# A change to a kernel

A Trainium2 kernel in Tile. Each change is traced through the code before it is run; then its result is given, and at the end why.

## The inputs

From the reference program:

~~~python
kernel_name = 'mk_conv_preact_d2_conv_nchw64_07db83'
~~~

The reference program's inputs, by name, type and shape:

~~~text
x: float32 [4, 64, 256, 256]
L0_conv_w_in: float32 [510, 64]
L0_conv_w_dw: float32 [170, 1, 3, 3]
L0_conv_fft_weight: float32 [170, 1, 1, 8, 5]
L0_conv_w_out: float32 [64, 170]
L1_conv_ln1_g: float32 [2, 64]
L1_conv_ln1_b: float32 [2, 64]
L1_conv_lam_re: float32 [2, 64]
L1_conv_lam_im: float32 [2, 64]
L1_conv_B_re: float32 [2, 64, 64]
L1_conv_B_im: float32 [2, 64, 64]
L1_conv_C_re: float32 [2, 64, 128]
L1_conv_C_im: float32 [2, 64, 128]
L1_conv_D: float32 [2, 64]
L1_conv_log_step: float32 [2, 64]
L1_conv_ln2_g: float32 [2, 64]
L1_conv_ln2_b: float32 [2, 64]
L1_conv_ff_enc: float32 [2, 64, 64]
L1_conv_ff_dec: float32 [2, 64, 64]
L1_conv_fusion_w: float32 [64, 128]
L1_conv_fusion_b: float32 [64]
~~~

## The kernel

This version passes the check below. Parts that the changes do not touch are left out, as marked.

~~~python
import math
from contextlib import ExitStack
import numpy as np
import concourse.bass as bass
import concourse.tile as tile
from concourse import mybir
from concourse._compat import with_exitstack
F32 = mybir.dt.float32
I32 = mybir.dt.int32
AF = mybir.ActivationFunctionType
ALU = mybir.AluOpType
PSUM = bass.MemoryType.PSUM
DRAM = bass.MemoryType.DRAM
C = 64
HID = 170
S = 256
P = 128
GROUPS = (64, 64, 42)
LN_EPS = 1e-5
GN_EPS = 1e-5
R0 = 8
NS0 = S // R0
R1 = 16
NS1 = S // R1
NCH = S * S // 16
SEG = 512
NSEG = NCH // SEG
def _layout(parts):
    at, n = {}, 0
    for name, width in parts:
        at[name] = (n, width)
        n += width
    return at, n
CONST_AT, CONST_N = _layout(
    [("ident", 128), ("swap", 128), ("nswap", 128), ("cen", 128), ("gm", 128), ("q2t", 128),
     ("qi2", 128), ("selt", 128), ("on2", 2), ("sgn", 1)]
)
W0_AT, W0_N = _layout([("gw", 384), ("ow", 384), ("wfr", 340), ("fwt", 170)])
PRM = ("lre", "lim", "lst", "d", "g1", "b1", "g2", "b2")
W1_AT, W1_N = _layout(
    [("bst", 64), ("bsw", 64), ("cf1", 64), ("cf2", 64), ("cb1", 64), ("cb2", 64),
     ("enc", 128), ("dec", 64), ("ft", 64)] + [(n, 1) for n in PRM] + [("fb", 1)]
)
def _constants():
    out = np.zeros((P, CONST_N), np.float64)
    def put(name, a):
        o, w = CONST_AT[name]
        out[: a.shape[0], o : o + w] = a
    eye = np.eye(P)
    swap = np.roll(eye, C, axis=0)
    put("ident", eye)
    put("swap", swap)
    put("nswap", -swap)
    put("cen", eye - np.kron(np.eye(2), np.full((C, C), 1.0 / C)))
    pair = np.kron(np.eye(C // 2), np.ones((2, 2)))
    put("gm", np.kron(np.ones((2, 2)), pair) / 4.0)
    put("on2", np.kron(np.eye(2), np.full((C, 1), 1.0 / C)))
    put("sgn", np.concatenate([-np.ones((C, 1)), np.ones((C, 1))]))
    r, c = np.meshgrid(np.arange(8), np.arange(8), indexing="ij")
    q, sel = [], []
    for k1 in range(8):
        for k2 in range(5):
            own = k1 in (0, 4) and k2 in (0, 4)
            if k2 in (0, 4) and k1 > 4:
                continue
            w = np.zeros(40)
            w[k1 * 5 + k2] += 0.5
            w[((8 - k1) % 8 if k2 in (0, 4) else k1) * 5 + k2] += 0.5
            ang = 2 * np.pi * (k1 * r + k2 * c) / 8
            q.append(np.cos(ang).ravel() / 8 * (1 if own else math.sqrt(2)))
            sel.append(w)
            if not own:
                q.append(np.sin(ang).ravel() / 8 * math.sqrt(2))
                sel.append(w)
    q, sel = np.array(q), np.array(sel)
    assert q.shape == (64, 64) and np.allclose(q @ q.T, np.eye(64))
    q = q.reshape(64, 8, 8)
    q2t = np.zeros((8, 2, 8, 2, 64))
    for pc in range(2):
        q2t[:, pc, :, pc, :] = q.transpose(1, 2, 0)
    q2t = q2t.reshape(128, 128)
    put("q2t", q2t)
    qi2 = q2t.reshape(4, 2, 16, 128).transpose(3, 1, 0, 2)
    put("qi2", qi2.reshape(128, 128))
    put("selt", np.concatenate([sel, sel]).T)
    return out.astype(np.float32)
@with_exitstack
def tile_kernel(ctx: ExitStack, tc: tile.TileContext, x, cst, w0, winp, wdwp, w1, out):
    nc = tc.nc
    nb = x.shape[0]
    def new(pool, shape, tag, bufs=None, dt=F32):
        return pool.tile(shape, dt, tag=tag, name=tag, **({} if bufs is None else {"bufs": bufs}))
    cpool = ctx.enter_context(tc.tile_pool(name="const", bufs=1))
    dpool = ctx.enter_context(tc.tile_pool(name="scratch", bufs=1, space=DRAM))
    gpool = ctx.enter_context(tc.tile_pool(name="gn", bufs=2))
    ct = new(cpool, [P, CONST_N], "ct")
    nc.sync.dma_start(out=ct, in_=cst)
    def con(name):
        o, w = CONST_AT[name]
        return ct[:, o : o + w]
    ident, swap, nswap = con("ident"), con("swap"), con("nswap")
    mhalf = new(cpool, [P, 32], "mhalf")
    nc.vector.memset(mhalf, -0.5)
    x1d = [new(dpool, [C, S, S], f"x1d{b}") for b in range(nb)]
    moments2 = [new(cpool, [P, 2], f"mv2_{b}") for b in range(nb)]
    def group_norm(mv, psum, tag, keep):
        ps = new(psum, [P, 512], tag)
        nc.tensor.matmul(ps[:, 0:1], lhsT=con("gm"), rhs=mv[:, 0:1], start=True, stop=True)
        nm = new(gpool, [P, 1], f"nm{keep}")
        nc.vector.tensor_scalar(nm, ps[:, 0:1], -1.0, None, ALU.mult)
        dev = new(gpool, [P, 1], "dev")
        nc.vector.tensor_tensor(dev, mv[:, 0:1], nm, ALU.add)
        var = new(gpool, [P, 1], "var")
        nc.vector.scalar_tensor_tensor(var, dev, dev, mv[:, 1:2], ALU.mult, ALU.add)
        ps2 = new(psum, [P, 512], tag)
        nc.tensor.matmul(ps2[:, 0:1], lhsT=con("gm"), rhs=var, start=True, stop=True)
        ve = new(gpool, [P, 1], "ve")
        nc.vector.tensor_scalar(ve, ps2[:, 0:1], GN_EPS, None, ALU.add)
        rs = new(gpool, [P, 1], f"rs{keep}")
        nc.gpsimd.tensor_tensor(rs, ve, mhalf[:, 0:1], ALU.pow)
        return nm, rs
    def normalise(o, i, nm, rs):
        nc.gpsimd.tensor_scalar(o, i, nm, rs, ALU.add, ALU.mult)
    with ExitStack() as l0:
        wp = l0.enter_context(tc.tile_pool(name="w0", bufs=1))
        ld = l0.enter_context(tc.tile_pool(name="ld0", bufs=2))
        wk = l0.enter_context(tc.tile_pool(name="wk0", bufs=2))
        pp = l0.enter_context(tc.tile_pool(name="ps0", bufs=2, space=PSUM))
        w0t = new(wp, [P, W0_N], "w0t")
        nc.sync.dma_start(out=w0t, in_=w0)
        def wt0(name):
            o, w = W0_AT[name]
            return w0t[:, o : o + w]
        gw = wt0("gw").rearrange("p (g m) -> p g m", g=3)
        ow = wt0("ow").rearrange("p (g m) -> p g m", g=3)
        sw = new(wp, [P, 18, P], "sw")
        with tc.tile_pool(name="prep0", bufs=1) as prep:
            dw = new(prep, [P, 18 * P], "dw")
            nc.sync.dma_start(out=sw.rearrange("p a b -> p (a b)"), in_=winp)
            nc.sync.dma_start(out=dw, in_=wdwp)
            nc.vector.tensor_tensor(sw.rearrange("p a b -> p (a b)"), sw.rearrange("p a b -> p (a b)"), dw, ALU.mult)
        wsp = new(wp, [P, 2, HID], "wsp")
        ps = new(pp, [P, 512], "f1", 1)
        nc.tensor.matmul(ps[:, :HID], lhsT=con("selt")[0:40, :], rhs=wt0("fwt")[0:40, :], start=True, stop=True)
        for k in range(2):
            nc.vector.tensor_copy(wsp[:, k, :], ps[:, :HID])
        def stat_chunk(b, s, stats):
            t = new(ld, [P, 4 * S], "sx", 3)
            for h in range(2):
                nc.sync.dma_start(
                    out=t[h * C : (h + 1) * C, :].rearrange("p (r w) -> p r w", r=4),
                    in_=x[b, :, h * 128 + s * 4 : h * 128 + s * 4 + 4, :],
                )
            for h in range(2):
                nc.vector.bn_stats(stats[:, 2 * s + h, :], t[:, h * 512 : (h + 1) * 512])
        out_stats = {}
        def load(b, s, nm, rs):
            if s == 0:
                out_stats[b] = new(wk, [P, 2 * NS0, 6], "stats2")
            r0 = s * R0
            er = new(ld, [P, 4, S], "er")
            pr = new(ld, [P, R0, 128], "pr")
            at = new(ld, [P, 5, S + 2], "at")
            for k in range(2):
                h = slice(k * C, (k + 1) * C)
                nc.sync.dma_start(out=pr[h], in_=x[b, :, r0 : r0 + R0, k * 128 : (k + 1) * 128])
            for k in range(2):
                h = slice(k * C, (k + 1) * C)
                lo = 1 if (s == 0 and k == 0) else 0
                hi = 4 if (s == NS0 - 1 and k == 1) else 5
                f = r0 - 1 + k + 2 * lo
                nc.sync.dma_start(out=at[h, lo:hi, 1 : S + 1], in_=x[b, :, f : f + 2 * (hi - lo) - 1 : 2, :])
                nc.sync.dma_start(out=er[h], in_=x[b, :, r0 + k : r0 + R0 : 2, :])
            pn = new(wk, [P, 8, R0, 16], "pn")
            normalise(pn, pr.rearrange("p r (j c) -> p j r c", c=16), nm, rs)
            nc.gpsimd.memset(at[:, :, 0 : S + 2 : S + 1], 0.0)
            lo, hi = (1 if s == 0 else 0), (4 if s == NS0 - 1 else 5)
            normalise(at[:, lo:hi, 1 : S + 1], at[:, lo:hi, 1 : S + 1], nm, rs)
            if s == 0:
                nc.gpsimd.memset(at[0:C, 0, 1 : S + 1], 0.0)
                normalise(at[C:P, 0, 1 : S + 1], at[C:P, 0, 1 : S + 1], nm[C:P], rs[C:P])
            if s == NS0 - 1:
                nc.gpsimd.memset(at[C:P, 4, 1 : S + 1], 0.0)
                normalise(at[0:C, 4, 1 : S + 1], at[0:C, 4, 1 : S + 1], nm[0:C], rs[0:C])
            en = new(wk, [P, 4, S], "en")
            normalise(en, er, nm, rs)
            hw = new(wk, [P, 8, 2, HID], "hw")
            return {"er": er, "at": at, "pn": pn, "en": en, "hw": hw, "b": b, "s": s, "stats2": out_stats[b]}
        def spec1(t, j):
            ps = new(pp, [P, 512], "f1", 1)
            nc.tensor.matmul(ps[:, : 2 * HID], lhsT=t["pn"][:, j].rearrange("p r c -> p (r c)"), rhs=wt0("wfr"), start=True, stop=True)
            hs = new(wk, [P, 2 * HID], "hs", 3)
            nc.scalar.copy(hs, ps[:, : 2 * HID])
            t["hs", j] = hs
        def spec2(t, j):
            ps = new(pp, [P, 512], "f2", 1)
            nc.tensor.matmul(ps[:, : 2 * HID], lhsT=con("q2t"), rhs=t.pop(("hs", j)), start=True, stop=True)
            nc.vector.tensor_tensor(
                t["hw"][:, j], ps[:, : 2 * HID].rearrange("p (k c) -> p k c", k=2), wsp, ALU.mult
            )
        def spectral(t):
            for j in range(8):
                spec1(t, j)
                if j:
                    spec2(t, j - 1)
                yield
            spec2(t, 7)
            yield
        def conv(t, half, g):
            c0 = half * 128
            ps = new(pp, [P, 4, 128], "sp")
            def tap(side, dx, first=False, last=False):
                nc.tensor.matmul(
                    ps, lhsT=sw[:, (g * 2 + side) * 3 + dx, :],
                    rhs=t["at"][:, side : side + 4, c0 + dx : c0 + dx + 128], start=first, stop=last,
                )
            tap(0, 0, first=True)
            n = GROUPS[g]
            for j in range(8):
                for o in range(2):
                    nc.tensor.matmul(
                        ps[o * C : o * C + n, :, j * 16 : (j + 1) * 16],
                        lhsT=t["hw"][:, j, half, g * C : g * C + n],
                        rhs=con("qi2")[:, o * C : (o + 1) * C].rearrange("p (m c) -> p m c", m=4),
                        start=False, stop=False,
                    )
            for side, dx in ((0, 1), (0, 2), (1, 0), (1, 1)):
                tap(side, dx)
            tap(1, 2, last=True)
            pg = new(pp, [P, 4, 128], "gate")
            nc.tensor.matmul(pg, lhsT=gw[:, g, :], rhs=t["en"][:, :, c0 : c0 + 128], start=True, stop=True)
            ge = new(wk, [P, 4, 128], "ge")
            nc.scalar.activation(ge, pg, AF.Gelu)
            fu = new(wk, [P, 4, 128], "fu")
            nc.vector.tensor_tensor(fu, ps, ge, ALU.mult)
            t["fu", half, g] = fu
        def project(t, half, g):
            if g == 0:
                t["po"] = new(pp, [P, 4, 128], "po")
            po = t["po"]
            nc.tensor.matmul(po, lhsT=ow[:, g, :], rhs=t.pop(("fu", half, g)), start=(g == 0), stop=(g == 2))
            if g < 2:
                return
            if half == 0:
                t["x1"] = new(wk, [P, 4, S], "x1")
            c0 = half * 128
            o = t["x1"][:, :, c0 : c0 + 128]
            nc.vector.tensor_tensor(o, po, t["er"][:, :, c0 : c0 + 128], ALU.add)
            nc.vector.bn_stats(t["stats2"][:, 2 * t["s"] + half, :], o)
            if half == 1:
                if t["s"] == NS0 - 1:
                    moments(moments2[t["b"]], t["stats2"])
                r0 = t["s"] * R0
                for k in range(2):
                    nc.sync.dma_start(
                        out=x1d[t["b"]][:, r0 + k : r0 + R0 : 2, :], in_=t["x1"][k * C : (k + 1) * C]
                    )
        def moments(mv, stats):
            nc.vector.bn_aggr(mv, stats.rearrange("p a b -> p (a b)"))
            return mv
        stats1 = new(wk, [P, 2 * NS0, 6], "stats1")
        for s in range(NS0):
            stat_chunk(0, s, stats1)
        norm = group_norm(moments(new(gpool, [P, 2], "mv"), stats1), pp, "gate", "1")
        cur = load(0, 0, *norm)
        for _ in spectral(cur):
            pass
        lag = None
        nxt_stats = None
        for b in range(nb):
            for s in range(NS0):
                if b + 1 < nb:
                    if s == 0:
                        nxt_stats = new(wk, [P, 2 * NS0, 6], "stats1")
                    stat_chunk(b + 1, s, nxt_stats)
                if s + 1 < NS0:
                    nxt = load(b, s + 1, *norm)
                elif b + 1 < nb:
                    norm = group_norm(moments(new(gpool, [P, 2], "mv"), nxt_stats), pp, "gate", "1")
                    nxt = load(b + 1, 0, *norm)
                else:
                    nxt = None
                steps = spectral(nxt) if nxt is not None else iter(())
                for half in range(2):
                    for g in range(3):
                        conv(cur, half, g)
                        if lag is not None:
                            project(*lag)
                        lag = (cur, half, g)
                        for _ in range(1 if g else 2):
                            next(steps, None)
                for _ in steps:
                    pass
                cur = nxt
        project(*lag)
    NA, NB = (16, 8), (33, 25)
    wda = [new(dpool, [P, NA[d] * P], f"wda{d}") for d in range(2)]
    wdb = [new(dpool, [P, NB[d] * P], f"wdb{d}") for d in range(2)]
    fxd = [new(dpool, [NS1, 2, P, 8 * S], f"fxd{b}") for b in range(nb)]
    prm = [new(cpool, [P, 9], f"prm{d}") for d in range(2)]
    decay = [new(cpool, [P, 1], f"decay{d}") for d in range(2)]
# ... lines 302 to 306 left out
    TS, TT, STT = nc.vector.tensor_scalar, nc.vector.tensor_tensor, nc.vector.scalar_tensor_tensor
    MAGIC = 12582912.0
    def par(d, name):
        k = (PRM + ("fb",)).index(name)
        return prm[d][:, k : k + 1]
    with ExitStack() as l1w:
        sp = l1w.enter_context(tc.tile_pool(name="prep1", bufs=1))
        pp = l1w.enter_context(tc.tile_pool(name="psw", bufs=4, space=PSUM))
        n_tmp = [0]
        def tmp(n=1, dt=F32):
            n_tmp[0] += 1
            return new(sp, [P, n], f"tmp{n_tmp[0]}", None, dt)
        def exp(v):
            a, n, r, p = tmp(), tmp(), tmp(), tmp()
# ... lines 321 to 337 left out
        def sincos(v):
# ... lines 339 to 342 left out
            rest = 2 * math.pi - 6.28125
            mid = float(np.float32(round(rest * 2**21) / 2**21))
            STT(r, n, -mid, r, ALU.mult, ALU.add)
            STT(r, n, -(rest - mid), r, ALU.mult, ALU.add)
# ... lines 347 to 353 left out
        def cmul(o_r, o_i, a_r, a_i, b_r, b_i):
            n = a_r.shape[-1]
            u, v = new(sp, [P, 256], "cm_u"), new(sp, [P, 256], "cm_v")
            TS(u[:, :n], a_i, b_i, None, ALU.mult)
            TS(v[:, :n], a_i, b_r, None, ALU.mult)
            STT(o_r, a_r, b_r, u[:, :n], ALU.mult, ALU.subtract)
            STT(o_i, a_r, b_i, v[:, :n], ALU.mult, ALU.add)
        def mul(a, b):
            o = tmp()
            TT(o, a, b, ALU.mult)
            return o
# ... lines 365 to 367 left out
        for d in range(2):
            wt = new(sp, [P, W1_N], "w1t")
            nc.sync.dma_start(out=wt, in_=w1[d])
            def w(name):
                o, n = W1_AT[name]
                return wt[:, o : o + n]
# ... lines 374 to 383 left out
            TT(step[d], mag, mag, ALU.mult)
            pr, pi = new(sp, [P, 17], "pr"), new(sp, [P, 17], "pi")
            nc.vector.memset(pr[:, 0:1], 1.0)
            nc.vector.memset(pi[:, 0:1], 0.0)
            nc.vector.tensor_copy(pr[:, 1:2], lbr)
            nc.vector.tensor_copy(pi[:, 1:2], lbi)
            for n in (1, 2, 4, 8):
                o = slice(n + 1, 2 * n + 1)
                cmul(pr[:, o], pi[:, o], pr[:, 1 : n + 1], pi[:, 1 : n + 1], pr[:, n : n + 1], pi[:, n : n + 1])
            nr, den, di = tmp(), mul(lre, lre), tmp()
            TS(nr, lbr, -1.0, None, ALU.add)
# ... lines 395 to 400 left out
            qr, qi = mul(qr, di), mul(qi, di)
            wr, wi = new(sp, [P, 17], "wr"), new(sp, [P, 17], "wi")
            cmul(wr, wi, pr, pi, qr, qi)
            def cols(tag):
                return new(sp, [P, 8], tag + "r"), new(sp, [P, 8], tag + "i")
            er, ei = new(sp, [P, 9], "pher"), new(sp, [P, 9], "phei")
            nc.vector.memset(er[:, 0:1], 1.0)
            nc.vector.memset(ei[:, 0:1], 0.0)
            cmul(er[:, 1:2], ei[:, 1:2], cs, sn, cs, sn)
            for n in (1, 2, 4):
                o = slice(n + 1, 2 * n + 1)
                cmul(er[:, o], ei[:, o], er[:, 1 : n + 1], ei[:, 1 : n + 1], er[:, n : n + 1], ei[:, n : n + 1])
            (e1r, e1i), (e2r, e2i), (ar, ai), (br, bi) = cols("ea"), cols("eb"), cols("ca"), cols("cb")
            cmul(e1r, e1i, er[:, 0:8], ei[:, 0:8], lbr, lbi)
            cmul(e2r, e2i, e1r, e1i, lbr, lbi)
            eneg = new(sp, [P, 8], "eneg")
            TS(eneg, ei[:, 1:9], -1.0, None, ALU.mult)
            cmul(ar, ai, er[:, 1:9], eneg, qr, qi)
            cmul(br, bi, ar, ai, lbr, lbi)
            (sr, si_), (dr, di_) = cols("su"), cols("di")
            for o, w_, op in ((sr, wr, ALU.add), (si_, wi, ALU.add), (dr, wr, ALU.subtract), (di_, wi, ALU.subtract)):
                TT(o, w_[:, 15:7:-1], w_[:, 0:8], op)
                TS(o, o, 0.5, None, ALU.mult)
# ... lines 424 to 433 left out
            ur, ui = r, i
            turns = new(sp, [P, 2, SEG], "turns")
            co, si = turns[:, 0], turns[:, 1]
            nc.vector.memset(co[:, 0:1], 1.0)
            nc.vector.memset(si[:, 0:1], 0.0)
            n = 1
            while n < SEG:
# ... lines 441 to 444 left out
                n *= 2
            TS(si, si, con("sgn"), None, ALU.mult)
            nc.sync.dma_start(out=turnd[d], in_=turns)
            su = tmp()
            TT(su, ui, con("sgn"), ALU.mult)
            TS(rot[d], ident, ur, None, ALU.mult)
            STT(rot[d], nswap, su, rot[d], ALU.mult, ALU.add)
            bsw = new(sp, [P, C], "bsw")
            TS(bsw, w("bsw"), con("sgn"), None, ALU.mult)
            u = new(sp, [P, C], "gu")
            def gmat(o, r, i):
                TS(u, w("bst"), r, None, ALU.mult)
                STT(o, bsw, i, u, ALU.mult, ALU.add)
            gx, gl = new(sp, [P, 7, C], "gx"), new(sp, [P, 7, C], "gl")
            gs, gd = new(sp, [P, 8, C], "gs"), new(sp, [P, 8, C], "gd")
            gb = new(sp, [P, 2, C], "gb")
            for j in range(7):
                gmat(gx[:, j], ar[:, j : j + 1], ai[:, j : j + 1])
# ... lines 463 to 466 left out
            for j in range(2):
                gmat(gb[:, j], wr[:, j : j + 1], wi[:, j : j + 1])
            wta = new(sp, [P, 16, P], "wta")
            wtb = new(sp, [P, 33, P], "wtb")
            def turned(o, *halves):
                ps = new(pp, [P, 512], "pw")
                for h, m in enumerate(halves):
                    nc.tensor.matmul(ps[h * C : (h + 1) * C, :P], lhsT=m, rhs=ident, start=True, stop=True)
                nc.vector.tensor_copy(o, ps[:, :P])
            for k, g in enumerate((gs, gd)):
                if d == 1:
                    for r in range(4):
                        turned(wta[:, k * 4 + r], g[:, 2 * r], g[:, 2 * r + 1])
                else:
                    for q in range(8):
                        turned(wta[:, k * 8 + q], g[:, q], g[:, q])
            nc.sync.dma_start(out=wda[d], in_=wta[:, : NA[d]].rearrange("p a b -> p (a b)"))
            for j in range(7):
                if d == 1:
                    turned(wtb[:, j], *((gl[:, j], gx[:, j]) if j < 4 else (gx[:, j], gl[:, j])))
                else:
                    turned(wtb[:, j], gl[:, j], gl[:, j])
                    turned(wtb[:, 7 + j], gx[:, j], gx[:, j])
            at_w = 7 if d == 1 else 14
            at_e = 9 if d == 1 else 17
            e0 = new(sp, [P, 2, C], "e0")
            c1, c2 = new(sp, [P, C], "c1"), new(sp, [P, C], "c2")
            for f, (n1, n2) in enumerate((("cf1", "cf2"), ("cb1", "cb2"))):
                TS(c1, w(n1), con("sgn"), -2.0, ALU.mult, ALU.mult)
                TS(c2, w(n2), -2.0, None, ALU.mult)
                def emat(o, r, i):
                    TS(u, c1, r, None, ALU.mult)
                    STT(o, c2, i, u, ALU.mult, ALU.add)
                emat(e0[:, f, :], pr[:, 0:1], pi[:, 0:1])
                for j in range(8):
                    for p, (r, i) in enumerate(((e1r, e1i), (e2r, e2i))):
                        h = 1 - p if (d == 1 and j >= 4) else p
                        emat(wtb[:, at_e + 8 * f + j, h * C : (h + 1) * C], r[:, j : j + 1], i[:, j : j + 1])
            dd = new(sp, [P, P], "dd")
            TS(dd, ident, par(d, "d"), None, ALU.mult)
            def inner(ps, hi, ho, kind):
                terms = ((0, 0), (0, 1)) if kind == 0 else ((1, kind - 1),)
                for n, (j, f) in enumerate(terms):
                    nc.tensor.matmul(
                        ps[hi * C : (hi + 1) * C, ho * C : (ho + 1) * C], lhsT=gb[:, j], rhs=e0[:, f, :],
                        start=(n == 0), stop=(n == len(terms) - 1),
                    )
# ... lines 514 to 550 left out
    stp = ctx.enter_context(tc.tile_pool(name="states", bufs=1))
# ... lines 552 to 556 left out
    def rows_of(s):
        for k in range(2):
            for hi in range(2):
                yield slice(k * C, (k + 1) * C), slice(4 * hi, 4 * hi + 4), s * R1 + 8 * hi + (k ^ hi)
    def along_columns(t, off, s):
        return t[:, off : off + NCH].rearrange("p (g q s) -> p s q g", g=16, q=16)[:, s]
    def along_rows(t, off, s, hi):
        o = off + s * S + hi * 128
        v = t[:, o : o + 128].rearrange("p (r k g) -> p k r g", r=4, k=2)
        return v[:, ::-1] if hi else v
    def variance(psv, i, sq):
        for k in range(4):
            nc.tensor.matmul(
                psv[:, (i * 4 + k) * 2 : (i * 4 + k) * 2 + 2], lhsT=sq[:, k * P : (k + 1) * P],
                rhs=con("on2"), start=True, stop=True,
            )
    def rstd(wk, psv):
        ve, r = new(wk, [P, 32], "ve"), new(wk, [P, 32], "rs")
        nc.vector.tensor_scalar(ve, psv[:, :32], LN_EPS, None, ALU.add)
        nc.gpsimd.tensor_tensor(r, ve, mhalf, ALU.pow)
        w = new(wk, [P, 32, C], "rw", 1)
        nc.vector.tensor_copy(w, r.unsqueeze(2).to_broadcast([P, 32, C]))
        return w
    def spread(ps, r, i):
        for k in range(4):
            n = (i * 4 + k) * 2
            nc.tensor.transpose(ps[:, k * P : (k + 1) * P], r[:, n : n + 2].rearrange("p a c -> p (a c)"), ident)
    def pass_a(b):
        with ExitStack() as es:
            wp = es.enter_context(tc.tile_pool(name="wa", bufs=1))
            ld = es.enter_context(tc.tile_pool(name="lda", bufs=2))
            wk = es.enter_context(tc.tile_pool(name="wka", bufs=2))
            pp = es.enter_context(tc.tile_pool(name="psa", bufs=2, space=PSUM))
# ... lines 590 to 599 left out
            def load(s):
                t = new(ld, [P, 8, S], "x")
                for h, r, row in rows_of(s):
                    nc.sync.dma_start(out=t[h, r], in_=x1d[b][:, row : row + 7 : 2, :])
                return t
# ... lines 605 to 689 left out
    def scan():
        with ExitStack() as es:
            wk = es.enter_context(tc.tile_pool(name="wks", bufs=3))
            pp = es.enter_context(tc.tile_pool(name="pss", bufs=2, space=PSUM))
            wp = es.enter_context(tc.tile_pool(name="ws", bufs=1))
# ... lines 695 to 699 left out
            def view(d, f, k):
                if f == 0:
                    return sf[d][:, 1 + k * SEG : 1 + (k + 1) * SEG]
                return sb[d][:, NCH - (k + 1) * SEG : NCH - k * SEG][:, ::-1]
            def turn(v, d, mat, tag):
                t1, t2 = new(wk, [P, SEG], f"{tag}1"), new(wk, [P, SEG], f"{tag}2")
                nc.vector.tensor_tensor(t1, v, turns[d][:, 0], ALU.mult)
                nc.gpsimd.tensor_tensor(t2, v, turns[d][:, 1], ALU.mult)
                ps = new(pp, [P, SEG], f"p{tag}")
                nc.tensor.matmul(ps, lhsT=ident, rhs=t1, start=True, stop=False)
                nc.tensor.matmul(ps, lhsT=mat, rhs=t2, start=False, stop=True)
                return ps
            todo = [(k, d, f) for k in range(NSEG) for d, f in chains]
            turned, scanned = {}, {}
            def step_scan(k, d, f):
                y = new(wk, [P, SEG], "y")
                nc.vector.tensor_tensor_scan(
                    y, decay[d].to_broadcast([P, SEG]), turned.pop((k, d, f)), init[d, f] if k else 0.0, ALU.mult, ALU.add
                )
                if k + 1 < NSEG:
                    ps = new(pp, [P, 512], "pi")
                    nc.tensor.matmul(ps[:, 0:1], lhsT=rot[d], rhs=y[:, SEG - 1 : SEG], start=True, stop=True)
                    init[d, f] = new(wk, [P, 1], f"in{d}{f}", 2)
                    nc.vector.tensor_copy(init[d, f], ps[:, 0:1])
                scanned[k, d, f] = y
            def step_back(k, d, f):
                ps = turn(scanned.pop((k, d, f)), d, nswap, "o")
                nc.scalar.copy(view(d, f, k), ps)
# ... lines 728 to 735 left out
    def pass_b(b):
        with ExitStack() as es:
            wp = es.enter_context(tc.tile_pool(name="wb", bufs=1))
            ld = es.enter_context(tc.tile_pool(name="ldb", bufs=2))
            wk = es.enter_context(tc.tile_pool(name="wkb", bufs=2))
            pp = es.enter_context(tc.tile_pool(name="psb", bufs=2, space=PSUM))
# ... lines 742 to 744 left out
            def load(s, d):
                fx = new(ld, [P, 8 * S], "fx", 3)
                nc.sync.dma_start(out=fx, in_=fxd[b][s, d])
                return fx
            def load_acc(s):
                t = new(ld, [P, 8, S], "acc", 2)
                for h, r, row in rows_of(s):
                    nc.sync.dma_start(out=t[h, r], in_=x1d[b][:, row : row + 7 : 2, :])
                return t
            def both(j, last):
                return slice(j, last + 1 - j, last - 2 * j) if 2 * j < last else slice(j, last - 1 - j, last - 2 * j)
            def carry(u):
                d, s = u["d"], u["s"]
                u["st"] = st = new(wk, [P, 8, 512], "st")
                if d == 1:
                    for f, t in enumerate((sf[1], sb[1])):
                        nc.scalar.copy(st[:, 0, f * 256 : (f + 1) * 256].rearrange("p (q g) -> p q g", q=16), along_columns(t, f, s))
                    return
                v = st[:, 0].rearrange("p (k f r g) -> p f k r g", k=2, f=2, r=8)
                for f, t in enumerate((sf[0], sb[0])):
                    for hi in range(2):
                        nc.scalar.copy(v[:, f, :, 4 * hi : 4 * hi + 4], along_rows(t, f, s, hi))
# ... lines 767 to 826 left out
            def centre(u, i):
                ps = new(pp, [P, 512], "px", 3)
                nc.tensor.matmul(ps, lhsT=con("cen"), rhs=u.pop(("xr", i)), start=True, stop=True)
                xc, sq = new(wk, [P, 512], "xc", 6), new(wk, [P, 512], "sq")
                nc.scalar.copy(xc, ps)
                nc.scalar.activation(sq, ps, AF.Square)
                u["xc", i], u["sq", i] = xc, sq
            def moment(u, i):
                if i == 0:
                    u["pv"] = new(pp, [P, 512], "pv", 1)
                variance(u["pv"], i, u.pop(("sq", i)))
                if i == 3:
                    u["r"] = rstd(wk, u["pv"])
            def scale(u, i):
                ps = new(pp, [P, 512], "px", 3)
                spread(ps, u["r"], i)
                z = new(wk, [P, 512], "z")
                nc.vector.tensor_tensor(z, u.pop(("xc", i)), ps, ALU.mult)
                u["z", i] = z
# ... lines 846 to 867 left out
            def unit(n):
                s, d = order[n]
                units.append({"s": s, "d": d, "fx": load(s, d)})
# ... lines 871 to 899 left out
def _arrays(i):
# ... lines 901 to 903 left out
    def at0(name):
        o, w = W0_AT[name]
        return w0[:, o : o + w]
    gw, ow = at0("gw").reshape(2, C, 3, 2, C), at0("ow").reshape(2, C, 3, 2, C)
    wfr = at0("wfr").reshape(2, C, 2, HID)
    winp = np.zeros((2, C, 3, 2, 3, 2, C), np.float32)
    wdwp = np.zeros((2, C, 3, 2, 3, 2, C), np.float32)
# ... lines 911 to 929 left out
    for d in range(2):
        def put(name, *halves):
            o, w = W1_AT[name]
            for h, a in enumerate(halves):
                w1[d, h * C : (h + 1) * C, o : o + w] = a
# ... lines 935 to 952 left out
def kernel(**inputs):
# ... lines 954 to 957 left out
    for name, a in _arrays(inputs).items():
        arrays[f"in_{name}_dram"] = a
        args.append(nc.dram_tensor(f"in_{name}_dram", a.shape, mybir.dt.from_np(a.dtype), kind="ExternalInput").ap())
    shape = arrays["in_x_dram"].shape
    args.append(nc.dram_tensor("out_0_dram", shape, F32, kind="ExternalOutput").ap())
# ... lines 963 to 967 left out
~~~

## The check

Each version is built for the chip and then run in the instruction-level simulator with its race detector on. The run must end, and the outputs must be finite and agree with the reference within bounds. A version can fail by a data race, a semaphore race, a deadlock, NaN or inf, wrong values, a read of memory that it has not written, or a refusal by the build. The simulator fills memory that was never written with NaN and refuses most reads of bytes that still belong to an earlier tile. Tile gives a tile its slot at its first write; tiles of one tag take their slots in the order in which the code first writes them, while other ready work may be reordered; a deadlock over slots is found when the kernel is built.

## Change 1, to the kernel above

~~~diff
--- before.py
+++ after.py
@@ -33,7 +33,7 @@
     return at, n
 CONST_AT, CONST_N = _layout(
     [("ident", 128), ("swap", 128), ("nswap", 128), ("cen", 128), ("gm", 128), ("q2t", 128),
-     ("qi2", 128), ("selt", 128), ("on2", 2), ("sgn", 1)]
+     ("qi2", 128), ("qa", 64), ("selt", 128), ("on2", 2), ("sgn", 1)]
 )
 W0_AT, W0_N = _layout([("gw", 384), ("ow", 384), ("wfr", 340), ("fwt", 170)])
 PRM = ("lre", "lim", "lst", "d", "g1", "b1", "g2", "b2")
@@ -74,13 +74,11 @@
                 sel.append(w)
     q, sel = np.array(q), np.array(sel)
     assert q.shape == (64, 64) and np.allclose(q @ q.T, np.eye(64))
-    q = q.reshape(64, 8, 8)
-    q2t = np.zeros((8, 2, 8, 2, 64))
+    put("q2t", np.kron(np.eye(2), q.T))
+    put("qa", np.concatenate([q, q]))
+    qi2 = np.zeros((2, 64, 2, 4, 2, 8))
     for pc in range(2):
-        q2t[:, pc, :, pc, :] = q.transpose(1, 2, 0)
-    q2t = q2t.reshape(128, 128)
-    put("q2t", q2t)
-    qi2 = q2t.reshape(4, 2, 16, 128).transpose(3, 1, 0, 2)
+        qi2[pc, :, :, :, pc] = q.reshape(64, 4, 2, 8).transpose(0, 2, 1, 3)
     put("qi2", qi2.reshape(128, 128))
     put("selt", np.concatenate([sel, sel]).T)
     return out.astype(np.float32)
@@ -103,8 +101,9 @@
     nc.vector.memset(mhalf, -0.5)
     x1d = [new(dpool, [C, S, S], f"x1d{b}") for b in range(nb)]
     moments2 = [new(cpool, [P, 2], f"mv2_{b}") for b in range(nb)]
-    def group_norm(mv, psum, tag, keep):
-        ps = new(psum, [P, 512], tag)
+    def group_norm(mv, psum, tag, keep, bank=(512,)):
+        ps = new(psum, [P, *bank], tag)
+        ps = ps[:, 0] if len(bank) > 1 else ps
         nc.tensor.matmul(ps[:, 0:1], lhsT=con("gm"), rhs=mv[:, 0:1], start=True, stop=True)
         nm = new(gpool, [P, 1], f"nm{keep}")
         nc.vector.tensor_scalar(nm, ps[:, 0:1], -1.0, None, ALU.mult)
@@ -112,7 +111,8 @@
         nc.vector.tensor_tensor(dev, mv[:, 0:1], nm, ALU.add)
         var = new(gpool, [P, 1], "var")
         nc.vector.scalar_tensor_tensor(var, dev, dev, mv[:, 1:2], ALU.mult, ALU.add)
-        ps2 = new(psum, [P, 512], tag)
+        ps2 = new(psum, [P, *bank], tag)
+        ps2 = ps2[:, 0] if len(bank) > 1 else ps2
         nc.tensor.matmul(ps2[:, 0:1], lhsT=con("gm"), rhs=var, start=True, stop=True)
         ve = new(gpool, [P, 1], "ve")
         nc.vector.tensor_scalar(ve, ps2[:, 0:1], GN_EPS, None, ALU.add)
@@ -125,7 +125,8 @@
         wp = l0.enter_context(tc.tile_pool(name="w0", bufs=1))
         ld = l0.enter_context(tc.tile_pool(name="ld0", bufs=2))
         wk = l0.enter_context(tc.tile_pool(name="wk0", bufs=2))
-        pp = l0.enter_context(tc.tile_pool(name="ps0", bufs=2, space=PSUM))
+        pp = l0.enter_context(tc.tile_pool(name="ps0", bufs=1, space=PSUM))
+        pt = l0.enter_context(tc.tile_pool(name="ps0t", bufs=2, space=PSUM))
         w0t = new(wp, [P, W0_N], "w0t")
         nc.sync.dma_start(out=w0t, in_=w0)
         def wt0(name):
@@ -133,17 +134,42 @@
             return w0t[:, o : o + w]
         gw = wt0("gw").rearrange("p (g m) -> p g m", g=3)
         ow = wt0("ow").rearrange("p (g m) -> p g m", g=3)
-        sw = new(wp, [P, 18, P], "sw")
+        ga, oa = new(wp, [P, P], "ga"), new(wp, [P, C], "oa")
+        for h in range(2):
+            p = slice(h * C, (h + 1) * C)
+            nc.vector.tensor_copy(ga[p].rearrange("p (g m) -> p g m", g=2), gw[p, 0:2, p])
+            nc.vector.tensor_copy(oa[p], ow[p, h, p])
+        sw = new(wp, [P, 3, 3, P], "sw")
+        xb = new(wp, [P, P], "xb")
+        taps = new(wp, [P, 9], "taps")
         with tc.tile_pool(name="prep0", bufs=1) as prep:
-            dw = new(prep, [P, 18 * P], "dw")
-            nc.sync.dma_start(out=sw.rearrange("p a b -> p (a b)"), in_=winp)
+            wi, dw = new(prep, [P, 18 * P], "wi"), new(prep, [P, 18 * P], "dw")
+            nc.sync.dma_start(out=wi, in_=winp)
             nc.sync.dma_start(out=dw, in_=wdwp)
-            nc.vector.tensor_tensor(sw.rearrange("p a b -> p (a b)"), sw.rearrange("p a b -> p (a b)"), dw, ALU.mult)
-        wsp = new(wp, [P, 2, HID], "wsp")
-        ps = new(pp, [P, 512], "f1", 1)
-        nc.tensor.matmul(ps[:, :HID], lhsT=con("selt")[0:40, :], rhs=wt0("fwt")[0:40, :], start=True, stop=True)
-        for k in range(2):
-            nc.vector.tensor_copy(wsp[:, k, :], ps[:, :HID])
+            wv, dv = (t.rearrange("p (g s x o n) -> p g s x o n", g=3, s=2, x=3, o=2) for t in (wi, dw))
+            lo, hi, every = slice(0, C), slice(C, P), slice(0, P)
+            for g in range(2):
+                for kind, p, side, o in ((0, every, 0, 0), (1, every, 1, 1), (2, lo, 1, 0), (2, hi, 0, 1)):
+                    nc.vector.tensor_tensor(
+                        sw[p, kind, :, g * C : (g + 1) * C], wv[p, g, side, :, o, :], dv[p, g, side, :, o, :], ALU.mult
+                    )
+            nc.vector.memset(xb, 0.0)
+            for o, p in enumerate((lo, hi)):
+                nc.vector.tensor_copy(xb[p, p], wv[p, 2, 0, 0, o, :])
+            wdv = wdwp.rearrange("p (g s x o n u) -> p g s x o n u", g=3, s=2, x=3, o=2, u=1)
+            for dy in range(3):
+                for dx in range(3):
+                    for k in range(2):
+                        nc.sync.dma_start(
+                            out=taps[k * C : (k + 1) * C, dy * 3 + dx : dy * 3 + dx + 1],
+                            in_=wdv[(dy % 2) * C, 2, dy // 2, dx, 0],
+                        )
+        wsp = new(wp, [P, HID], "wsp")
+        ps = new(pt, [P, 2, 512], "two")
+        nc.tensor.matmul(ps[:, 0, :HID], lhsT=con("selt")[0:40, :], rhs=wt0("fwt")[0:40, :], start=True, stop=True)
+        nc.vector.tensor_copy(wsp, ps[:, 0, :HID])
+        fr = new(pp, [P, 4, 128], "fr")
+        nc.vector.memset(fr, 0.0)
         def stat_chunk(b, s, stats):
             t = new(ld, [P, 4 * S], "sx", 3)
             for h in range(2):
@@ -153,14 +179,14 @@
                 )
             for h in range(2):
                 nc.vector.bn_stats(stats[:, 2 * s + h, :], t[:, h * 512 : (h + 1) * 512])
-        out_stats = {}
+        out_stats, last_at = {}, {}
         def load(b, s, nm, rs):
             if s == 0:
                 out_stats[b] = new(wk, [P, 2 * NS0, 6], "stats2")
             r0 = s * R0
-            er = new(ld, [P, 4, S], "er")
+            er = new(ld, [P, 4, S], "er", 3)
             pr = new(ld, [P, R0, 128], "pr")
-            at = new(ld, [P, 5, S + 2], "at")
+            at = new(ld, [P, 5, S + 2], "at", 3)
             for k in range(2):
                 h = slice(k * C, (k + 1) * C)
                 nc.sync.dma_start(out=pr[h], in_=x[b, :, r0 : r0 + R0, k * 128 : (k + 1) * 128])
@@ -171,8 +197,8 @@
                 f = r0 - 1 + k + 2 * lo
                 nc.sync.dma_start(out=at[h, lo:hi, 1 : S + 1], in_=x[b, :, f : f + 2 * (hi - lo) - 1 : 2, :])
                 nc.sync.dma_start(out=er[h], in_=x[b, :, r0 + k : r0 + R0 : 2, :])
-            pn = new(wk, [P, 8, R0, 16], "pn")
-            normalise(pn, pr.rearrange("p r (j c) -> p j r c", c=16), nm, rs)
+            pn = new(wk, [P, 16, R0, 8], "pn")
+            normalise(pn, pr.rearrange("p r (j c) -> p j r c", c=8), nm, rs)
             nc.gpsimd.memset(at[:, :, 0 : S + 2 : S + 1], 0.0)
             lo, hi = (1 if s == 0 else 0), (4 if s == NS0 - 1 else 5)
             normalise(at[:, lo:hi, 1 : S + 1], at[:, lo:hi, 1 : S + 1], nm, rs)
@@ -184,66 +210,146 @@
                 normalise(at[0:C, 4, 1 : S + 1], at[0:C, 4, 1 : S + 1], nm[0:C], rs[0:C])
             en = new(wk, [P, 4, S], "en")
             normalise(en, er, nm, rs)
-            hw = new(wk, [P, 8, 2, HID], "hw")
-            return {"er": er, "at": at, "pn": pn, "en": en, "hw": hw, "b": b, "s": s, "stats2": out_stats[b]}
-        def spec1(t, j):
-            ps = new(pp, [P, 512], "f1", 1)
-            nc.tensor.matmul(ps[:, : 2 * HID], lhsT=t["pn"][:, j].rearrange("p r c -> p (r c)"), rhs=wt0("wfr"), start=True, stop=True)
-            hs = new(wk, [P, 2 * HID], "hs", 3)
-            nc.scalar.copy(hs, ps[:, : 2 * HID])
-            t["hs", j] = hs
-        def spec2(t, j):
-            ps = new(pp, [P, 512], "f2", 1)
-            nc.tensor.matmul(ps[:, : 2 * HID], lhsT=con("q2t"), rhs=t.pop(("hs", j)), start=True, stop=True)
+            xat, xen = new(wk, [P, 5, S + 2], "xat"), new(wk, [P, 4, S + 2], "xen")
+            for t in (xat, xen):
+                nc.gpsimd.memset(t[:, :, 0 : S + 2 : S + 1], 0.0)
+            return {
+                "er": er, "at": at, "pn": pn, "en": en, "b": b, "s": s, "stats2": out_stats[b], "xat": xat, "xen": xen,
+                "hw": new(wk, [P, 2, 8, HID], "hw"),
+            }
+        TRIPLES = ((0, 3), (3, 6), (6, 8))
+        def spec1(t, i):
+            j0, j1 = TRIPLES[i]
+            ps = new(pt, [P, 2, 512], "two")
+            for j in range(j0, j1):
+                for h in range(2):
+                    p = slice(h * C, (h + 1) * C)
+                    nc.tensor.matmul(
+                        ps[:, h, (j - j0) * HID : (j - j0 + 1) * HID],
+                        lhsT=t["pn"][p, 2 * j : 2 * j + 2].rearrange("p j r c -> p (j r c)"),
+                        rhs=wt0("wfr")[p, h * HID : (h + 1) * HID], start=True, stop=True,
+                    )
+            n = (j1 - j0) * HID
+            hs = new(wk, [P, 2, 3 * HID], "hs")
+            nc.scalar.copy(hs[:, :, :n], ps[:, :, :n])
+            t["hs", i] = hs
+        def spec2(t, i):
+            j0, j1 = TRIPLES[i]
+            n = (j1 - j0) * HID
+            hs = t.pop(("hs", i))
+            ps = new(pt, [P, 2, 512], "two")
+            for h in range(2):
+                nc.tensor.matmul(ps[:, h, :n], lhsT=con("q2t"), rhs=hs[:, h, :n], start=True, stop=True)
+            for h in range(2):
+                nc.vector.tensor_tensor(
+                    t["hw"][:, h, j0:j1], ps[:, h, :n].rearrange("p (j c) -> p j c", c=HID),
+                    wsp.unsqueeze(1).to_broadcast([P, j1 - j0, HID]), ALU.mult,
+                )
+        def inputs_b(t, name, src, lo):
+            ps = new(pt, [P, 2, 512], "two").rearrange("p q (r c) -> p (q r) c", c=S)
+            for i in range(2):
+                nc.tensor.matmul(ps[:, 2 * i : 2 * i + 2], lhsT=xb, rhs=src[:, 2 * i : 2 * i + 2], start=True, stop=True)
+            nc.scalar.copy(t[name][:, lo : lo + 4, 1 : S + 1], ps)
+        def pairs_b(t):
+            b, s = t["b"], t["s"]
+            if s == 0:
+                ps = new(pt, [P, 2, 512], "two").rearrange("p q (r c) -> p (q r) c", c=S)
+                nc.tensor.matmul(ps[:, 0], lhsT=xb, rhs=t["at"][:, 0, 1 : S + 1], start=True, stop=True)
+                nc.scalar.copy(t["xat"][:, 0, 1 : S + 1], ps[:, 0])
+            else:
+                nc.scalar.copy(t["xat"][:, 0], last_at[b][:, 4])
+            inputs_b(t, "xat", t["at"][:, 1:5, 1 : S + 1], 1)
+            last_at[b] = t["xat"]
+        def conv_a(t, half):
+            c0 = half * 128
+            pg = new(pt, [P, 2, 512], "two")
+            for k in range(2):
+                p = slice(k * C, (k + 1) * C)
+                nc.tensor.matmul(pg[:, k], lhsT=ga[p], rhs=t["en"][p, :, c0 : c0 + 128], start=True, stop=True)
+            ge = new(wk, [P, 2, 8, 64], "ge")
+            for k in range(2):
+                nc.scalar.activation(
+                    ge[:, :, k::2].rearrange("p q m c -> p m q c"), pg[:, k].rearrange("p (m q c) -> p m q c", m=4, q=2), AF.Gelu
+                )
+            ps = new(pp, [P, 2, 8, 64], "sp")
+            pv = ps.rearrange("p q (m k) c -> p q k m c", k=2)
+            def pairs(dx):
+                for k in range(2):
+                    for q in range(2):
+                        c = c0 + q * 64 + dx
+                        nc.tensor.matmul(
+                            pv[:, q, k], lhsT=sw[:, k, dx, :], rhs=t["at"][:, k : k + 4, c : c + 64],
+                            start=(dx == 0 and k == 0), stop=False,
+                        )
+            def halves(turn):
+                for dx in range(3):
+                    for k in range(2):
+                        p, q = slice(k * C, (k + 1) * C), k ^ turn
+                        c = c0 + q * 64 + dx
+                        nc.tensor.matmul(
+                            pv[:, q, k], lhsT=sw[p, 2, dx, :], rhs=t["at"][p, 1 - k : 5 - k, c : c + 64],
+                            start=False, stop=False,
+                        )
+                for jj in range(4):
+                    for pc in range(2):
+                        p, q = slice(pc * C, (pc + 1) * C), pc ^ turn
+                        nc.tensor.matmul(
+                            ps[:, q, :, jj * 16 + pc * 8 : jj * 16 + pc * 8 + 8], lhsT=t["hw"][p, half, jj + 4 * q, 0:128],
+                            rhs=con("qa")[p].rearrange("p (r c) -> p r c", r=8), start=False, stop=(turn == 1 and jj == 3),
+                        )
+            pairs(0)
+            halves(0)
+            pairs(1)
+            pairs(2)
+            halves(1)
+            fu = new(wk, [P, 2, 8, 64], "fu", 3)
             nc.vector.tensor_tensor(
-                t["hw"][:, j], ps[:, : 2 * HID].rearrange("p (k c) -> p k c", k=2), wsp, ALU.mult
+                fu.rearrange("p q r c -> p (q r c)"), ps.rearrange("p q r c -> p (q r c)"), ge, ALU.mult
             )
-        def spectral(t):
-            for j in range(8):
-                spec1(t, j)
-                if j:
-                    spec2(t, j - 1)
-                yield
-            spec2(t, 7)
-            yield
-        def conv(t, half, g):
-            c0 = half * 128
-            ps = new(pp, [P, 4, 128], "sp")
-            def tap(side, dx, first=False, last=False):
-                nc.tensor.matmul(
-                    ps, lhsT=sw[:, (g * 2 + side) * 3 + dx, :],
-                    rhs=t["at"][:, side : side + 4, c0 + dx : c0 + dx + 128], start=first, stop=last,
-                )
-            tap(0, 0, first=True)
-            n = GROUPS[g]
+            t["fu", half] = fu
+        def inverse_b(t, half):
+            if half == 0:
+                t["acc"] = new(wk, [P, 4, S], "acc", 1)
+            n = HID - 128
             for j in range(8):
                 for o in range(2):
                     nc.tensor.matmul(
-                        ps[o * C : o * C + n, :, j * 16 : (j + 1) * 16],
-                        lhsT=t["hw"][:, j, half, g * C : g * C + n],
+                        fr[o * C : o * C + n, :, j * 16 : (j + 1) * 16], lhsT=t["hw"][:, half, j, 128:HID],
                         rhs=con("qi2")[:, o * C : (o + 1) * C].rearrange("p (m c) -> p m c", m=4),
-                        start=False, stop=False,
+                        start=True, stop=True,
                     )
-            for side, dx in ((0, 1), (0, 2), (1, 0), (1, 1)):
-                tap(side, dx)
-            tap(1, 2, last=True)
-            pg = new(pp, [P, 4, 128], "gate")
-            nc.tensor.matmul(pg, lhsT=gw[:, g, :], rhs=t["en"][:, :, c0 : c0 + 128], start=True, stop=True)
-            ge = new(wk, [P, 4, 128], "ge")
-            nc.scalar.activation(ge, pg, AF.Gelu)
-            fu = new(wk, [P, 4, 128], "fu")
-            nc.vector.tensor_tensor(fu, ps, ge, ALU.mult)
-            t["fu", half, g] = fu
-        def project(t, half, g):
-            if g == 0:
-                t["po"] = new(pp, [P, 4, 128], "po")
-            po = t["po"]
-            nc.tensor.matmul(po, lhsT=ow[:, g, :], rhs=t.pop(("fu", half, g)), start=(g == 0), stop=(g == 2))
-            if g < 2:
-                return
+            c0 = half * 128
+            nc.vector.scalar_tensor_tensor(
+                t["acc"][:, :, c0 : c0 + 128], t["xat"][:, 0:4, c0 : c0 + 128], taps[:, 0:1], fr, ALU.mult, ALU.add
+            )
+        def gate_b(t):
+            ps = new(pt, [P, 2, 512], "two").rearrange("p q (r c) -> p (q r) c", c=S)
+            for i in range(2):
+                nc.tensor.matmul(ps[:, 2 * i : 2 * i + 2], lhsT=gw[:, 2, :], rhs=t["en"][:, 2 * i : 2 * i + 2, :], start=True, stop=True)
+            t["geb"] = new(wk, [P, 4, S], "geb")
+            nc.scalar.activation(t["geb"], ps, AF.Gelu)
+        def tap_b(t, k):
+            dy, dx = k // 3, k % 3
+            src = (t["xat"][:, 0:4], t["xen"], t["xat"][:, 1:5])[dy]
+            nc.vector.scalar_tensor_tensor(
+                t["acc"], src[:, :, dx : dx + S], taps[:, k : k + 1], t["acc"], ALU.mult, ALU.add
+            )
+        def fuse_b(t):
+            t["fub"] = new(wk, [P, 4, S], "fub", 1)
+            nc.vector.tensor_tensor(t["fub"], t["acc"], t["geb"], ALU.mult)
+        def project(t, half):
+            po = new(pp, [P, 4, 128], "po")
+            c0 = half * 128
+            nc.tensor.matmul(po, lhsT=ow[:, 2, :], rhs=t["fub"][:, :, c0 : c0 + 128], start=True, stop=False)
+            fu = t.pop(("fu", half)).rearrange("p q (m k) c -> p q k m c", k=2)
+            for q in range(2):
+                for k in range(2):
+                    nc.tensor.matmul(
+                        po[k * C : (k + 1) * C, :, q * 64 : (q + 1) * 64], lhsT=oa, rhs=fu[:, q, k],
+                        start=False, stop=(q == 1),
+                    )
             if half == 0:
                 t["x1"] = new(wk, [P, 4, S], "x1")
-            c0 = half * 128
             o = t["x1"][:, :, c0 : c0 + 128]
             nc.vector.tensor_tensor(o, po, t["er"][:, :, c0 : c0 + 128], ALU.add)
             nc.vector.bn_stats(t["stats2"][:, 2 * t["s"] + half, :], o)
@@ -258,14 +364,32 @@
         def moments(mv, stats):
             nc.vector.bn_aggr(mv, stats.rearrange("p a b -> p (a b)"))
             return mv
+        def norm_of(stats):
+            return group_norm(moments(new(gpool, [P, 2], "mv"), stats), pt, "two", "1", (2, 512))
+        def prepare(t):
+            spec1(t, 0)
+            yield
+            pairs_b(t)
+            spec2(t, 0)
+            yield
+            spec1(t, 1)
+            yield
+            inputs_b(t, "xen", t["en"], 0)
+            spec2(t, 1)
+            yield
+            spec1(t, 2)
+            gate_b(t)
+            yield
+            spec2(t, 2)
+            yield
         stats1 = new(wk, [P, 2 * NS0, 6], "stats1")
         for s in range(NS0):
             stat_chunk(0, s, stats1)
-        norm = group_norm(moments(new(gpool, [P, 2], "mv"), stats1), pp, "gate", "1")
+        norm = norm_of(stats1)
         cur = load(0, 0, *norm)
-        for _ in spectral(cur):
+        for _ in prepare(cur):
             pass
-        lag = None
+        prev = None
         nxt_stats = None
         for b in range(nb):
             for s in range(NS0):
@@ -276,23 +400,35 @@
                 if s + 1 < NS0:
                     nxt = load(b, s + 1, *norm)
                 elif b + 1 < nb:
-                    norm = group_norm(moments(new(gpool, [P, 2], "mv"), nxt_stats), pp, "gate", "1")
+                    norm = norm_of(nxt_stats)
                     nxt = load(b + 1, 0, *norm)
                 else:
                     nxt = None
-                steps = spectral(nxt) if nxt is not None else iter(())
-                for half in range(2):
-                    for g in range(3):
-                        conv(cur, half, g)
-                        if lag is not None:
-                            project(*lag)
-                        lag = (cur, half, g)
-                        for _ in range(1 if g else 2):
-                            next(steps, None)
+                steps = prepare(nxt) if nxt is not None else iter(())
+                inverse_b(cur, 0)
+                conv_a(cur, 0)
+                next(steps, None)
+                next(steps, None)
+                inverse_b(cur, 1)
+                for k in (1, 2, 3, 4):
+                    tap_b(cur, k)
+                if prev is not None:
+                    project(prev, 0)
+                next(steps, None)
+                conv_a(cur, 1)
+                for k in (5, 6):
+                    tap_b(cur, k)
+                next(steps, None)
+                if prev is not None:
+                    project(prev, 1)
+                for k in (7, 8):
+                    tap_b(cur, k)
+                fuse_b(cur)
                 for _ in steps:
                     pass
-                cur = nxt
-        project(*lag)
+                prev, cur = cur, nxt
+        for half in range(2):
+            project(prev, half)
     NA, NB = (16, 8), (33, 25)
     wda = [new(dpool, [P, NA[d] * P], f"wda{d}") for d in range(2)]
     wdb = [new(dpool, [P, NB[d] * P], f"wdb{d}") for d in range(2)]
~~~

### Trace

1. Hunks in order.
- `CONST_AT` gains `qa` (64 columns); `q2t` and `qi2` are rebuilt.
- `group_norm` takes `bank`, so its PSUM tiles can be `[P,2,512]`.
- PSUM pool `pp` drops to `bufs=1`; new pool `pt` has `bufs=2`, tag `two`.
- New weights `ga`, `oa`, `sw [P,3,3,P]`, `xb`, `taps` (18 small DMAs), `wsp [P,HID]`; PSUM tile `fr` is zeroed once.
- `load`: `er` and `at` get 3 slots, `pn` is `[P,16,8,8]`, new `xat`, `xen`, and `hw [P,2,8,HID]`.
- `spec1`, `spec2`, `inputs_b`, `pairs_b`, `conv_a`, `inverse_b`, `gate_b`, `tap_b`, `fuse_b`, `project` replace `spectral`, `conv` and the old `project`.
- `prepare` and a new main loop; `project` lags by one strip.

2. PSUM. `two` is 2 banks × 2 slots = 4; `fr` 1, `sp` (1024 fp32) 2, `po` 1. The total is 8 banks, exactly full. Each `two` tile is read only inside the function that writes it, so its slots recycle. `spec1` outputs reach column 3·170 = 510 ≤ 512, inside one bank.

3. Row tiles. The Trainium skill, "PSUM — Partial Sum Buffer", states that different row tiles must not write one bank at once. `spec1` sends half `h` to bank `h`, and `pg[:, k]` sends half `k` to bank `k`. In `halves`, `q = k ^ turn` puts rows 0–63 and rows 64–127 in different banks within one turn. The mapping flips between turns, with the full-row `pairs(1)` and `pairs(2)` between them. No bank gets two half-row writers side by side.

4. Accumulation in `sp`. `pairs(0)`, k=0, issues `start=True` once per bank q; k=1 then finds its bits cleared and overwrites; all later matmuls add. The same page names this idiom: a first flag only on the first matmul in the bank, with disjoint columns. In `po` the first matmul covers the whole bank with `start=True`, and the four `oa` matmuls add.

5. `fr`. Each `inverse_b` matmul has start and stop set, which clears bits and keeps data. It writes partitions 0–41 and 64–105. Partitions 42–63 and 106–127 are read by the `scalar_tensor_tensor`; `nc.vector.memset(fr, 0.0)` supplies them, and `fr` is one persistent tile. That instruction has one PSUM input and runs on VectorE.

6. Slots with the lag. In trip s, `load(s+1)` first-writes `er`, while `er(s-1)` is read by `project(prev, ·)` later in that trip: three live tiles, and `"er", 3` covers them. `fu` first writes run (s,0), then `project(prev,0)` frees (s−1,0), then (s,1). At (s,0) the live set is (s−1,0), (s−1,1), (s,0) = 3; at (s,1) it is (s−1,1), (s,0), (s,1) = 3, matching `"fu", 3`. `fub` has 1 slot, and `fuse_b(cur)` follows `project(prev, 1)`. `acc(s)` waits on `fuse_b(s-1)`, earlier in the code. `xat(s+1)` is memset in `load` and needs the slot of `xat(s-1)`, last read in trip s−1. `xen`, `geb`, `hw` and `en` hold cur and nxt only. `stats2(b+1)` appears while `stats2(b)` is open: 2 slots suffice. No cycle forms.

7. First reads. `xat`: pad columns memset, rows 1–4 from `inputs_b`, row 0 from the matmul at s=0, otherwise from `last_at[b][:, 4]`. Row 4 of strip s−1 holds image rows r0−1 and r0 on the two halves, which is row 0 of strip s. That tile is `cur`, still live. `hs[:, h, :n]` is read with the `n` it was written with. `sw` kind 2 is written `lo` and `hi` for both g. Steps 1–4 of `prepare(nxt)` run inline and 5–6 in the drain, so `geb` and `hw` are complete before the next trip.

8. Convolution values. `at` low half row i is image row r0−1+2i, high half r0+2i. Even outputs (k=0) need dy0 = low m, dy1 = high m (side 0, o 0, kind 0, rows `0:4`), dy2 = low m+1 (side 1, o 0, `lo`, rows `1:5`). Odd outputs need dy1 = low m+1, dy2 = high m+1 (side 1, o 1, kind 1, rows `1:5`), dy0 = high m (side 0, o 1, `hi`, rows `0:4`). The table in the `kind` loop matches. For group 2, `xat[0:4]`, `xen`, `xat[1:5]` give dy 0, 1, 2 on both halves. `taps` reads partition half `dy % 2`, side `dy // 2`, o 0, consistent with the same layout.

9. `xb`. The high block reads `wv[hi, 2, 0, 0, 1]`. Odd output row 2m+1 with side 0 high input row 2m is dy0, a real tap, so `winp` must hold the weight there, as must low, side 0, o 0. The fill of `winp` and `wdwp` in `_arrays` is left out, so the replication of `wdwp` over input channels is not checked here.

10. Spectral values. `pn[p, 2j:2j+2]` flattens as (patch, r, c), matching `kron(eye(2), q.T)`. Column of pair j, patch pc is 16j+8pc; `halves` writes q·64 + jj·16 + pc·8 with j = jj+4q, the same. Each pc meets both q over the two turns. `qi2` rows (pc, coef) and columns (o, m, pc', c) take `q[coef, 2m+o, c]`, as `inverse_b` needs. `ge[:, :, k::2]` places row 2m+k, in the order of `ps`.

11. Operand legality. The `fu` product mixes flat `[P,1024]` views with 4-D `ge`; counts and order agree, and the printed lines do not show whether the builder wants equal shapes. The `taps` DMA moves `[64,1]` from a 64-element run, with a unit last dim. `pv[:, q, k]` has runs of 64 within one bank. Two-bank ScalarE reads are allowed by the Trainium skill, "Advanced Engine Details and Errata". Two-SBUF-input VectorE products start on the same partitions.

12. SBUF bytes per partition. `ct` 4364; small `const` and `gn` tiles about 1000. `w0`: 5112+512+256+4608+512+64+704 = 11768. `ld0`: `sx` 12288, `er` 12288, `pr` 8192, `at` 3·5184 = 15552; sum 48320. `wk0`: `stats1` 3072, `stats2` 3072, `pn` 8192, `en` 8192, `xat` 10368, `xen` 8256, `hw` 21760, `hs` 8192, `ge` 8192, `fu` 12288, `acc` 4096, `geb` 8192, `fub` 4096, `x1` 8192; sum 116160. Total about 181,600. `prep0` adds 18432 at most, giving about 200,000 against roughly 212,992. Later `const` tiles are partly left out. The margin exceeds 5 KiB while these pools are open.

13. Weighing. No step reached a fault. The remaining risks are a build objection to the mixed shapes of step 11 and the half-row writes into `sp`. The riskiest new access is the read of all of `fr`, closed by `nc.vector.memset(fr, 0.0)`; the `sp` writes are separated by `q = k ^ turn`. The version is expected to pass.

Verdict before the run: it passes the check (chance of passing: 66 in 100).

### Result

The version failed with a data race.

~~~text
PsumBankConflict: PSUM bank conflict (core 0): PE WRITE(sp_450) and the earlier PE WRITE(sp_450) both use PSUM bank 2, partitions 0-31, and nothing orders them: the earlier instruction is PE instruction #68 and engine PE is only synchronized with PE instructions through #41. PSUM collision: two Tensor Engine matmuls from different row tiles (stationary operands at SBUF partitions 64 and 0, tiling mode 64x128) write the same PSUM bank quadrant (partitions 0-127 and 0-127) without ordering. The PE array runs different row tiles of one tiling mode concurrently; on trn2 this is NRT error 1004 (PSUM_COLLISION) at 4 or more fp32 columns per matmul and silently wrong sums at 1-2 columns.
Prior Instruction I-468 :  PE Matmult out=[dt.float32@sp_450_set+568:[[1024, 128], [64, 8], [1, 8]]] in=[dt.float32@ct_63_set+70720:[[1091, 64], [1, 64]], dt.float32@hw_343_set+175270:[[2720, 64], [1, 128]]] start_tensor_calc=False stop_tensor_calc=False tile_size=(64, 128) tile_position=(64, 0) 
Current Instruction I-477 :  PE Matmult out=[dt.float32@sp_450_set+512:[[1024, 128], [128, 4], [1, 64]]] in=[dt.float32@at_324_set+322:[[1290, 64], [258, 4], [1, 64]], dt.float32@sw_98_set+768:[[1152, 64], [1, 128]]] start_tensor_calc=False stop_tensor_calc=False tile_size=(64, 128) tile_position=(0, 0) 
~~~

## Trying a fix

Both writes hit the bank q=1 of `sp`. I-468 is in `halves(0)`: output offset 568 = 512 + 3·16 + 8, so jj=3, pc=1, q = 1^0 = 1, with `hw` rows from partition 64. I-477 is in `halves(1)`: offset 512, k=0, dx=0, q = 0^1 = 1, `at` and `sw` rows from partition 0. The eight matmuls of `pairs(1)` and `pairs(2)` between them add no wait. The added line `p, q = slice(k * C, (k + 1) * C), k ^ turn`, with `pc ^ turn` beside it, exchanges row tiles between banks without a wait. A repair must give each bank one row tile for good. Keying banks by output row parity does so for the taps, since k fixes the input half. The inverse needs both patches in either parity, so it takes all 128 rows with `qi2`, as `inverse_b` does. `spec1` and `pg` already keep one row tile per bank.

~~~diff
--- before.py
+++ after.py
@@ -34,5 +34,5 @@
 CONST_AT, CONST_N = _layout(
     [("ident", 128), ("swap", 128), ("nswap", 128), ("cen", 128), ("gm", 128), ("q2t", 128),
-     ("qi2", 128), ("qa", 64), ("selt", 128), ("on2", 2), ("sgn", 1)]
+     ("qi2", 128), ("selt", 128), ("on2", 2), ("sgn", 1)]
 )
 W0_AT, W0_N = _layout([("gw", 384), ("ow", 384), ("wfr", 340), ("fwt", 170)])
@@ -76,5 +76,4 @@
     assert q.shape == (64, 64) and np.allclose(q @ q.T, np.eye(64))
     put("q2t", np.kron(np.eye(2), q.T))
-    put("qa", np.concatenate([q, q]))
     qi2 = np.zeros((2, 64, 2, 4, 2, 8))
     for pc in range(2):
@@ -267,44 +266,35 @@
                 p = slice(k * C, (k + 1) * C)
                 nc.tensor.matmul(pg[:, k], lhsT=ga[p], rhs=t["en"][p, :, c0 : c0 + 128], start=True, stop=True)
-            ge = new(wk, [P, 2, 8, 64], "ge")
-            for k in range(2):
-                nc.scalar.activation(
-                    ge[:, :, k::2].rearrange("p q m c -> p m q c"), pg[:, k].rearrange("p (m q c) -> p m q c", m=4, q=2), AF.Gelu
-                )
-            ps = new(pp, [P, 2, 8, 64], "sp")
-            pv = ps.rearrange("p q (m k) c -> p q k m c", k=2)
+            ge = new(wk, [P, 2, 512], "ge")
+            nc.scalar.activation(ge, pg, AF.Gelu)
+            ps = new(pp, [P, 2, 512], "sp")
+            pv = ps.rearrange("p k (m c) -> p k m c", m=4)
             def pairs(dx):
+                c = c0 + dx
                 for k in range(2):
-                    for q in range(2):
-                        c = c0 + q * 64 + dx
-                        nc.tensor.matmul(
-                            pv[:, q, k], lhsT=sw[:, k, dx, :], rhs=t["at"][:, k : k + 4, c : c + 64],
-                            start=(dx == 0 and k == 0), stop=False,
-                        )
-            def halves(turn):
-                for dx in range(3):
-                    for k in range(2):
-                        p, q = slice(k * C, (k + 1) * C), k ^ turn
-                        c = c0 + q * 64 + dx
-                        nc.tensor.matmul(
-                            pv[:, q, k], lhsT=sw[p, 2, dx, :], rhs=t["at"][p, 1 - k : 5 - k, c : c + 64],
-                            start=False, stop=False,
-                        )
-                for jj in range(4):
-                    for pc in range(2):
-                        p, q = slice(pc * C, (pc + 1) * C), pc ^ turn
-                        nc.tensor.matmul(
-                            ps[:, q, :, jj * 16 + pc * 8 : jj * 16 + pc * 8 + 8], lhsT=t["hw"][p, half, jj + 4 * q, 0:128],
-                            rhs=con("qa")[p].rearrange("p (r c) -> p r c", r=8), start=False, stop=(turn == 1 and jj == 3),
-                        )
+                    nc.tensor.matmul(
+                        pv[:, k], lhsT=sw[:, k, dx, :], rhs=t["at"][:, k : k + 4, c : c + 128],
+                        start=(dx == 0), stop=False,
+                    )
             pairs(0)
-            halves(0)
+            for j in range(8):
+                for k in range(2):
+                    nc.tensor.matmul(
+                        pv[:, k, :, j * 16 : (j + 1) * 16], lhsT=t["hw"][:, half, j, 0:128],
+                        rhs=con("qi2")[:, k * C : (k + 1) * C].rearrange("p (m c) -> p m c", m=4),
+                        start=False, stop=False,
+                    )
             pairs(1)
             pairs(2)
-            halves(1)
-            fu = new(wk, [P, 2, 8, 64], "fu", 3)
-            nc.vector.tensor_tensor(
-                fu.rearrange("p q r c -> p (q r c)"), ps.rearrange("p q r c -> p (q r c)"), ge, ALU.mult
-            )
+            for dx in range(3):
+                c = c0 + dx
+                for k in range(2):
+                    p = slice(k * C, (k + 1) * C)
+                    nc.tensor.matmul(
+                        pv[:, k], lhsT=sw[p, 2, dx, :], rhs=t["at"][p, 1 - k : 5 - k, c : c + 128],
+                        start=False, stop=(dx == 2),
+                    )
+            fu = new(wk, [P, 2, 512], "fu", 3)
+            nc.vector.tensor_tensor(fu, ps, ge, ALU.mult)
             t["fu", half] = fu
         def inverse_b(t, half):
@@ -342,11 +332,7 @@
             c0 = half * 128
             nc.tensor.matmul(po, lhsT=ow[:, 2, :], rhs=t["fub"][:, :, c0 : c0 + 128], start=True, stop=False)
-            fu = t.pop(("fu", half)).rearrange("p q (m k) c -> p q k m c", k=2)
-            for q in range(2):
-                for k in range(2):
-                    nc.tensor.matmul(
-                        po[k * C : (k + 1) * C, :, q * 64 : (q + 1) * 64], lhsT=oa, rhs=fu[:, q, k],
-                        start=False, stop=(q == 1),
-                    )
+            fu = t.pop(("fu", half)).rearrange("p k (m c) -> p k m c", m=4)
+            for k in range(2):
+                nc.tensor.matmul(po[k * C : (k + 1) * C], lhsT=oa, rhs=fu[:, k], start=False, stop=True)
             if half == 0:
                 t["x1"] = new(wk, [P, 4, S], "x1")
~~~

Half-row taps from partition 0 now write only bank k=0 of `sp`, those from partition 64 only bank k=1; every other writer of `sp` uses all rows. Each bank opens with one full 512-column start, and `ge`, `fu` and `project` share the layout (parity, m, column). `sp`, `ge` and `fu` keep their sizes. The risk is a fault further on that the first one hid: a value resting on the left-out fill of `winp` and `wdwp`, or the slot order of the lagged loop. Chance of passing: 80 in 100.

The patched version passed the check.

The run confirms that the patched version passes the check; it was not run on a chip. The patch cures the fault: neither bank of `sp` is written from both half-row tiles, and no wait was added. The try said that a repair "must give each bank one row tile for good". That is too strict: a semaphore-backed wait between the two row tiles would meet the rule as well. The patch gives up part of the change: the inverse inside `conv_a` no longer uses half-row matmuls or `qa`, while the taps keep theirs. The regrouping of `ge`, `fu` and `project` was not tested alone. No other place to mend shows.

## Why change 1 failed

The deciding rule is in the message and in the Trainium skill, "PSUM — Partial Sum Buffer": different row tiles must not write one bank at once, and software must synchronise them. The two sources agree. Before the change `conv` was safe because every stationary operand there spanned 128 rows.

Harm on a chip is not shown here. Neither version was run on one, and the message reports that nothing orders the two writes. It does not show that they would overlap in time with eight full-row matmuls between them.

The trace in hindsight. Step 3 reached the place and closed it wrongly: "The mapping flips between turns, with the full-row `pairs(1)` and `pairs(2)` between them. No bank gets two half-row writers side by side." It assumed that distance in the TensorE queue orders two row tiles. The page it cited asks for synchronisation by software.

Listing the half-row writers of each bank over both turns would have shown the exchange. Step 13 says "the `sp` writes are separated by `q = k ^ turn`". That holds only within one turn; across turns the expression creates the conflict. The riskiest access was this one, not the read of `fr`.

The bank count of step 2 and the slot counts of step 6 hold. The mixed-shape `fu` product doubted in step 11 did not stop the build of the failing version. In the patched version its operands have one shape.

To carry over. When matmuls with part-row stationary operands write one PSUM tile, list the row tiles that write each bank, in each 32-partition quadrant, over the tile's whole life. Where a quadrant of a bank passes from one row tile to another of the same tiling mode, look for a semaphore-backed wait or an explicit drain, and do not count other matmuls issued in between as one.
